# A change to a kernel

A Trainium2 kernel in Tile for eight cores. Each change is traced through the code before it is run; then its result is given, and at the end why.

## The reference

~~~python
import numpy as np
import jax
import jax.numpy as jnp
def _softmax(x, axis=-1):
    return jax.nn.softmax(x, axis=axis)
def _gelu(x):
    return jax.nn.gelu(x, approximate=True)
def _silu(x):
    return jax.nn.silu(x)
def _sigmoid(x):
    return jax.nn.sigmoid(x)
def _layernorm(x, axis=-1, eps=1e-05):
    m = jnp.mean(x, axis=axis, keepdims=True)
    v = jnp.var(x, axis=axis, keepdims=True)
    return (x - m) / jnp.sqrt(v + eps)
def _scatter_add(tgt, idx, src, axis=0):
    return tgt.at[idx].add(src)
def _segment_sum(src, seg, n):
    return jax.ops.segment_sum(src, seg, n)
kernel_name = 'mk_recurrent_d1_jaxref_r4_894da2'
def setup_float32(seed: int=0):
    np.random.seed(seed)
    _w = jnp.asarray
    def _L0_attn_setup():
        import jax, jax.numpy as jnp
        import numpy as np
        HIDDEN = 512
        KEY = 512
        EPS = 1e-05
        key = jax.random.key(0)
        k1, k2, k3 = jax.random.split(key, 3)
        B, S = (4, 512)
        x = jax.random.normal(k1, (B, S, HIDDEN), dtype=jnp.float32)
        bq = 1.0 / np.sqrt(HIDDEN)
        qkv = jax.random.uniform(k2, (HIDDEN, KEY * 3), minval=-bq, maxval=bq, dtype=jnp.float32)
        bo = 1.0 / np.sqrt(KEY)
        o_proj = jax.random.uniform(k3, (KEY, HIDDEN), minval=-bo, maxval=bo, dtype=jnp.float32)
        gamma = jnp.ones((HIDDEN,), dtype=jnp.float32)
        beta = jnp.zeros((HIDDEN,), dtype=jnp.float32)
        return {'x': x, 'qkv': qkv, 'o_proj': o_proj, 'gamma': gamma, 'beta': beta}
    _L0_attn_in = _L0_attn_setup()
    def _L0_ffn_setup():
        import jax, jax.numpy as jnp
        import numpy as np
        from jax import lax
        E = 8
        K = 2
        D = 512
        H = 352
        NS = 2
        B, T = (2, 512)
        EPS = 1e-20
        HS = H * NS
        def _silu(v):
            return v * jax.nn.sigmoid(v)
        key = jax.random.key(0)
        ks = jax.random.split(key, 8)
        s = 0.02
        return {'x': jax.random.normal(ks[0], (B, T, D), jnp.float32), 'router_w': jax.random.normal(ks[1], (E, D), jnp.float32) * 0.006, 'wg': jax.random.normal(ks[2], (E, D, H), jnp.float32) * s, 'wu': jax.random.normal(ks[3], (E, D, H), jnp.float32) * s, 'wd': jax.random.normal(ks[4], (E, H, D), jnp.float32) * s, 'sg': jax.random.normal(ks[5], (D, HS), jnp.float32) * s, 'su': jax.random.normal(ks[6], (D, HS), jnp.float32) * s, 'sd': jax.random.normal(ks[7], (HS, D), jnp.float32) * s}
    _L0_ffn_in = _L0_ffn_setup()
    _d = {'L0_attn_x': _L0_attn_in['x'], 'L0_attn_qkv': _L0_attn_in['qkv'], 'L0_attn_o_proj': _L0_attn_in['o_proj'], 'L0_attn_gamma': _L0_attn_in['gamma'], 'L0_attn_beta': _L0_attn_in['beta'], 'L0_ffn_router_w': _L0_ffn_in['router_w'], 'L0_ffn_wg': _L0_ffn_in['wg'], 'L0_ffn_wu': _L0_ffn_in['wu'], 'L0_ffn_wd': _L0_ffn_in['wd'], 'L0_ffn_sg': _L0_ffn_in['sg'], 'L0_ffn_su': _L0_ffn_in['su'], 'L0_ffn_sd': _L0_ffn_in['sd']}
    _x0 = _d['L0_attn_x']
    _d['L0_attn_x'] = jax.random.normal(jax.random.fold_in(jax.random.key(0), 1), (4, 1024, 512), dtype=_x0.dtype)
    del _x0
    return _d
def reference_float32(L0_attn_x, L0_attn_qkv, L0_attn_o_proj, L0_attn_gamma, L0_attn_beta, L0_ffn_router_w, L0_ffn_wg, L0_ffn_wu, L0_ffn_wd, L0_ffn_sg, L0_ffn_su, L0_ffn_sd):
    def _L0_attn_ref(x, qkv, o_proj, gamma, beta):
        import jax, jax.numpy as jnp
        import numpy as np
        HIDDEN = 512
        KEY = 512
        EPS = 1e-05
        residual = x
        mu = jnp.mean(x, axis=-1, keepdims=True)
        var = jnp.mean((x - mu) ** 2, axis=-1, keepdims=True)
        x_norm = (x - mu) / jnp.sqrt(var + EPS) * gamma + beta
        q = x_norm @ qkv[:, :KEY]
        k = x_norm @ qkv[:, KEY:2 * KEY]
        v = x_norm @ qkv[:, 2 * KEY:]
        scale = 1.0 / jnp.sqrt(jnp.float32(KEY))
        scores = jnp.einsum('bsk,btk->bst', q, k) * scale
        S_len = x.shape[1]
        causal = jnp.tril(jnp.ones((S_len, S_len), dtype=bool))
        scores = jnp.where(causal[None], scores, -jnp.inf)
        attn = jax.nn.softmax(scores, axis=-1)
        out = attn @ v
        out = out @ o_proj
        return out + residual
    def _L0_ffn_ref(x, router_w, wg, wu, wd, sg, su, sd):
        import jax, jax.numpy as jnp
        import numpy as np
        from jax import lax
        E = 8
        K = 2
        D = 512
        H = 352
        NS = 2
        B, T = (2, 512)
        EPS = 1e-20
        HS = H * NS
        def _silu(v):
            return v * jax.nn.sigmoid(v)
        b, t, d = x.shape
        xf = x.reshape(b * t, d)
        n = xf.shape[0]
        gates = jax.nn.softmax(xf @ router_w.T, axis=-1)
        topv, topi = lax.top_k(gates, K)
        masked = jnp.zeros_like(gates).at[jnp.arange(n)[:, None], topi].set(topv)
        masked = masked / (masked.sum(axis=-1, keepdims=True) + EPS)
        def step(acc, p):
            wg_e, wu_e, wd_e, g_e = p
            y = _silu(xf @ wg_e) * (xf @ wu_e) @ wd_e
            return (acc + y * g_e[:, None], None)
        routed, _ = lax.scan(step, jnp.zeros_like(xf), (wg, wu, wd, masked.T))
        shared = _silu(xf @ sg) * (xf @ su) @ sd
        return (routed + shared).reshape(b, t, d)
    x = L0_attn_x
    xn = _layernorm(x, axis=-1)
    s = _L0_attn_ref(xn, L0_attn_qkv, L0_attn_o_proj, L0_attn_gamma, L0_attn_beta)
    g = _silu(_L0_ffn_ref(xn, L0_ffn_router_w, L0_ffn_wg, L0_ffn_wu, L0_ffn_wd, L0_ffn_sg, L0_ffn_su, L0_ffn_sd))
    x = x + s * g
    return x
_drawn_inputs = setup_float32
def setup_float32(seed=0):
    import zlib
    import numpy as np
    out = dict(_drawn_inputs(seed))
    spreads = {'L0_attn_gamma': (1.0, 0.6), 'L0_attn_beta': (0.0, 0.8)}
    factors = {'L0_attn_qkv': 8.0,
     'L0_attn_o_proj': 8.0,
     'L0_ffn_router_w': 4.543,
     'L0_ffn_wg': 3.986,
     'L0_ffn_wu': 3.902,
     'L0_ffn_wd': 3.905}
    for name, (base, spread) in spreads.items():
        noise = np.random.default_rng([zlib.crc32(name.encode()), seed]).standard_normal(out[name].shape)
        drawn = base * np.exp(spread * noise) if base else spread * noise
        out[name] = jnp.asarray(drawn.astype(out[name].dtype))
    for name, factor in factors.items():
        out[name] = (out[name] * factor).astype(out[name].dtype)
    return out
def setup_inputs():
    return {k: jnp.asarray(v).astype(jnp.bfloat16) for k, v in setup_float32(0).items()}
def reference(**inputs):
    out = reference_float32(**{k: v.astype(jnp.float32) for k, v in inputs.items()})
    return jax.tree.map(lambda v: v.astype(jnp.bfloat16), out)
~~~

## The kernel

This version passes the check below. Parts that the changes do not touch are left out, as marked.

~~~python
import numpy as np
import concourse.bass as bass
import concourse.tile as tile
from concourse import mybir
from concourse.libnrt import (
    PhysicalAddress,
    get_dma_mask_from_physical,
    logical_to_physical_core_id,
)
from concourse.masks import make_identity
BF = mybir.dt.bfloat16
FH = mybir.dt.float16
F32 = mybir.dt.float32
I32 = mybir.dt.int32
U32 = mybir.dt.uint32
ALU = mybir.AluOpType
ACT = mybir.ActivationFunctionType
AX = mybir.AxisListType.X
PSUM = bass.MemoryType.PSUM
P = 128
D = 512
KT = 4
E = 8
H = 352
HS = 704
NJ = 4
EPS = 1e-5
NEG = -1e30
SCALE = 1.0 / float(np.sqrt(512.0))
HT = [(0, 128), (128, 128), (256, 96)]
C = 168
NS = C * E
DX = D + E
CR = C - 64
NY = (E + E // 2) * P
ST = [(i * 128, min(128, HS - i * 128)) for i in range(6)]
WB = 5
def input_shard_spec():
    return {"L0_attn_x": (("core_a", "core_b"), None, None)}
def kernel(tc, ins, outs):
# ... lines 41 to 44 left out
    sp, act, dve, pool, pe = nc.sync, nc.scalar, nc.vector, nc.gpsimd, nc.tensor
# ... lines 46 to 50 left out
    sel_tab = nc.inline_tensor(
        np.stack([np.tile(np.float32([[SCALE, 0.0, 1.0, 0.0]]), (P, 1)), np.tile(np.float32([[0.0, 1.0, 0.0, 1.0]]), (P, 1))])
# ... lines 53 to 56 left out
    xd = nc.dram_tensor("xn_rows", [NJ * P, DX], FH)
    yd = nc.dram_tensor("yd_slots", [NY + 1, D], BF)
    with (
        tc.sbuf_pool(name="const", bufs=1) as cp,
        tc.sbuf_pool(name="work", bufs=2) as wp,
        tc.tile_pool(name="ps1", bufs=8, space=PSUM) as ps1,
        tc.manual_schedule(engines={mybir.EngineType.PE, mybir.EngineType.Activation, mybir.EngineType.DVE}),
    ):
        def bank(shape, dt=F32):
            return ps1.tile(shape, dt, name="bank", tag="mm")
        fins = [cp.tile([P, D], BF, name=f"fin{j}") for j in range(NJ)]
        sg = cp.tile([P, KT, HS], BF, name="sg", tag="L0")
        su = cp.tile([P, KT, HS], BF, name="su", tag="L1")
        sd = cp.tile([P, 6, D], BF, name="sd", tag="L2")
        hS = cp.tile([P, 6, NJ * P], BF, name="hS", tag="L3")
        with tc.manual_schedule():
            wz = cp.tile([P, D], BF, name="wz")
            dve.memset(wz[:], 1.0)
            zt = cp.tile([P, DX], FH, name="zt")
            dve.memset(zt[:], 0.0)
            rw_sb = cp.tile([E, D], BF, name="rw_sb")
            act.dma_start(out=rw_sb[:], in_=ins["L0_ffn_router_w"][:, :])
            gam = cp.tile([P, KT], BF, name="gam")
            bet = cp.tile([P, KT], BF, name="bet")
            sel = cp.tile([P, 4], F32, name="sel")
            hsel = cp.tile([P, 1], F32, name="hsel")
            xv = x[0].rearrange("(j h p) d -> h p j d", j=NJ, h=2, p=P)
            x_own = [cp.tile([P, D], BF, name=f"x_own{j}") for j in range(NJ)]
            x_oth = cp.tile([P, NJ, D], BF, name="x_oth")
            wl = cp.tile([P, KT, D], BF, name="wl", tag="d4")
            wks = cp.tile([P, D], BF, name="wks")
            wos = cp.tile([P, KT, P], BF, name="wos")
            SA = 3 * P
            def load_shared(dst, name, c0, c1):
                sp.dma_start(out=dst[:, :, c0:c1], in_=ins[name][:, c0:c1].rearrange("(k p) h -> p k h", p=P))
            for j in range(NJ):
# ... lines 93 to 110 left out
            for e in range(E):
                wg.append(cp.tile([P, KT, H], BF, name="wg_", tag="wg", bufs=WB))
                wu.append(cp.tile([P, KT, H], BF, name="wu_", tag="wu", bufs=WB))
                wd.append(cp.tile([P, 3, D], BF, name="wd_", tag="wd", bufs=WB))
            def load_expert(e):
                d = sp.dma_start(out=wg[e][:], in_=ins["L0_ffn_wg"][e].rearrange("(k p) h -> p k h", p=P))
                if e == 1:
                    tc.add_manual_dep(d.ins, rows0.ins.name, mybir.DependencyInfo(mybir.DependencyClass.Sync, mybir.DependencyReason.DATA),
                                      reason="rows first")
                sp.dma_start(out=wu[e][:], in_=ins["L0_ffn_wu"][e].rearrange("(k p) h -> p k h", p=P))
                sp.dma_start(out=wd[e][:, 0:2, :], in_=ins["L0_ffn_wd"][e, 0:256, :].rearrange("(k p) h -> p k h", p=P))
                sp.dma_start(out=wd[e][0:96, 2, :], in_=ins["L0_ffn_wd"][e, 256:352, :])
            idb = cp.tile([P, P], BF, name="idb")
            make_identity(nc, idb[:])
            idh = cp.tile([P, P], FH, name="idh")
            dve.tensor_copy(idh[:], idb[:])
            mhalf = cp.tile([P, NJ], F32, name="mhalf")
            pool.memset(mhalf[:], -0.5)
            ones = cp.tile([P, P], BF, name="ones")
            pool.memset(ones[:], 1.0)
            ioe_i = cp.tile([P, E], I32, name="ioe_i")
            pool.iota(ioe_i[:], pattern=[[1, E]], base=0, channel_multiplier=0)
            rid_i = cp.tile([P, NJ], I32, name="rid_i")
            pool.iota(rid_i[:], pattern=[[P, NJ]], base=1, channel_multiplier=1)
            tri = cp.tile([P, P], BF, name="tri")
            pool.memset(tri[:], 1.0)
            pool.affine_select(out=tri[:], in_=tri[:], compare_op=ALU.is_gt, fill=0.0,
                               base=0, pattern=[[1, P]], channel_multiplier=-1)
            xs = cp.tile([P, NJ, DX], FH, name="xs")
            rid = cp.tile([P, NJ], FH, name="rid")
            pool.tensor_copy(rid[:], rid_i[:])
            iot_i = cp.tile([P, D], I32, name="iot_i", tag="a4")
            pool.iota(iot_i[:], pattern=[[1, D]], base=0, channel_multiplier=0)
            iot = cp.tile([P, D], FH, name="iot")
            pool.tensor_copy(iot[:], iot_i[:])
            ioe = cp.tile([P, E], F32, name="ioe")
            ioc = cp.tile([P, E], F32, name="ioc")
            dve.tensor_copy(ioe[:], ioe_i[:])
            dve.tensor_scalar(out=ioc[:], in0=ioe[:], scalar1=float(P), scalar2=None, op0=ALU.mult)
            iod = cp.tile([P, E], F32, name="iod")
            dve.tensor_scalar(out=iod[:], in0=ioe[:], scalar1=-64.0, scalar2=float(E * P - CR), op0=ALU.mult, op1=ALU.add)
            def transp(dst, src, ident, dt, eng):
                pt = bank([P, KT, P], dt)
                for k in range(KT):
                    pe.transpose(pt[:, k, :], src[:, k * P : (k + 1) * P], ident)
                if eng == "v":
                    dve.tensor_copy(dst, pt[:])
                else:
                    act.copy(dst, pt[:])
            def spin(n):
                pz = bank([P, D])
                for i in range(n):
                    pe.matmul(pz[:], lhsT=wz[:, 0:P], rhs=wz[:], start=True, stop=True)
            xn = xs[:, :, 0:D]
            gates = xs[:, :, D : D + E]
            rwT = cp.tile([P, KT, E], BF, name="rwT")
# ... lines 167 to 171 left out
            xrT = cp.tile([P, KT, NJ * P], BF, name="xrT", tag="a4")
# ... lines 173 to 182 left out
            sumw = cp.tile([P, E], F32, name="sumw")
            act.copy(sumw[:], plg[:, NJ, :])
            mv = cp.tile([P, 2, NJ, 2], F32, name="mv")
            ve = cp.tile([P, NJ], F32, name="ve")
            r1 = cp.tile([P, NJ], F32, name="r1")
            ve2 = cp.tile([P, 2, NJ], F32, name="ve2")
            rr = cp.tile([P, 2, NJ], F32, name="rr")
            nb = cp.tile([P, 2, NJ], F32, name="nb")
            def stats(w, j, src):
                st = wp.tile([P, 6], F32, name="st", bufs=4)
                dve.bn_stats(st[:], src)
                dve.bn_aggr(mv[:, w, j, :], st[:])
            def norm1(h):
                s2 = slice(2 * h, 2 * h + 2)
                dve.tensor_scalar(out=ve[:, s2], in0=mv[:, 0, s2, 1], scalar1=EPS, scalar2=None, op0=ALU.add)
                pool.tensor_tensor(out=r1[:, s2], in0=ve[:, s2], in1=mhalf[:, 0:2], op=ALU.pow)
            def xnorm(j):
                dve.tensor_scalar(out=xn[:, j, :], in0=x_own[j][:], scalar1=mv[:, 0, j, 0:1], scalar2=r1[:, j : j + 1],
                                  op0=ALU.subtract, op1=ALU.mult)
            def norm2(w):
                pool.tensor_scalar(out=ve2[:, w], in0=mv[:, w, :, 1], scalar1=1.0 + EPS, scalar2=EPS * EPS, op0=ALU.mult, op1=ALU.add)
                pool.tensor_tensor(out=rr[:, w], in0=ve2[:, w], in1=mhalf[:], op=ALU.pow)
# ... lines 205 to 213 left out
            xnT = cp.tile([P, KT, NJ * P], FH, name="xnT", tag="b4")
            def xn_t(j):
                transp(xnT[:, :, j * P : (j + 1) * P], xn[:, j, :], idh[:], FH, "s")
            wlT = cp.tile([P, KT, D], BF, name="wlT", tag="c4")
            def wl_t(t):
                transp(wlT[:, :, t * P : (t + 1) * P], wl[:, t, :], idb[:], BF, "s")
# ... lines 220 to 223 left out
            SH = [P, NJ, E]
            lg = cp.tile(SH, F32, name="lg")
            lg2 = cp.tile(SH, F32, name="lg2")
            nmr = cp.tile([P, NJ], F32, name="nmr")
# ... lines 228 to 233 left out
            top = cp.tile([P, NJ, 8], F32, name="top")
            idx = cp.tile([P, NJ, 8], U32, name="idx")
# ... lines 236 to 239 left out
            ev = cp.tile(SH, F32, name="ev")
            ex = cp.tile(SH, F32, name="ex")
            dve.tensor_tensor(out=ev[:], in0=lg[:], in1=top[:, :, 0:1].broadcast_to(SH), op=ALU.subtract)
            idf = cp.tile([P, 2, NJ], F32, name="idf")
            dve.tensor_copy(idf[:].rearrange("p s j -> p j s"), idx[:, :, 0:2])
            oh = cp.tile([P, 2, NJ, E], F32, name="oh")
# ... lines 246 to 249 left out
            mm_ = cp.tile(SH, BF, name="mm_")
            dve.tensor_tensor(out=mm_[:], in0=oh[:, 0], in1=oh[:, 1], op=ALU.add)
            def up_half(w, i, g=None, c=None):
                o, n = ST[i]
                g = bank([P, D]) if g is None else g
                c = c or slice(0, D)
                for k in range(KT):
                    pe.matmul(g[0:n, c], lhsT=w[:, k, o : o + n], rhs=xnT[:, k, c], start=(k == 0), stop=(k == KT - 1))
                return g
            def up_act(i, g):
                n = ST[i][1]
                sl = wp.tile([P, D], BF, name="sl")
                act.activation(sl[0:n, :], g[0:n, :], ACT.Silu)
                return sl
            def up_mul(i, sl, u):
                n = ST[i][1]
                dve.tensor_tensor(out=hS[0:n, i, :], in0=sl[0:n, :], in1=u[0:n, :], op=ALU.mult)
            def shared_up(i):
                g = up_half(sg, i)
                sl = up_act(i, g)
                up_mul(i, sl, up_half(su, i))
# ... lines 271 to 290 left out
            sgu = cp.tile([P, KT, P], BF, name="sgu")
            ssum = cp.tile([P, NJ], F32, name="ssum")
            den = cp.tile([P, NJ], F32, name="den")
            ovf = cp.tile(SH, F32, name="ovf")
            sf = cp.tile([P, 2, NJ], F32, name="sf")
            slotg = cp.tile([P, 2, NJ], I32, name="slotg")
            exm = cp.tile(SH, F32, name="exm")
            dve.tensor_tensor(out=exm[:], in0=ex[:], in1=mm_[:], op=ALU.mult)
            dve.tensor_reduce(out=ssum[:], in_=ex[:], axis=AX, op=ALU.add)
            rk = cp.tile(SH, F32, name="rk")
# ... lines 301 to 315 left out
            cmx = cp.tile([P, 1], F32, name="cmx")
            flag = cp.tile([P, 1], I32, name="flag")
            for j in range(NJ):
                pe.matmul(pcn[:], lhsT=ones[:], rhs=mm_[:, j, :], start=(j == 0), stop=(j == NJ - 1))
            sp.dma_start(out=xd.ap().rearrange("(j p) d -> p j d", p=P), in_=xs[:])
            load_expert(0)
            oneh = [cp.tile([P, E // 2, NJ, C], FH, name="oneh", tag="xhT")]
            pidx = [bank([P, E + E // 2])]
            idxs = cp.tile([P, E + E // 2], I32, name="idxs")
            xm = [cp.tile([P, DX], FH, name=f"xm{e}") for e in range(E)]
            xr = [cp.tile([P, DX], FH, name=f"xr{q}") for q in range(E // 2)]
            def onehot(e):
                for j in range(NJ):
                    dve.tensor_scalar(out=oneh[e // 4][:, e % 4, j, :], in0=iot[:, 0:C], scalar1=rk[:, j, e : e + 1], scalar2=None, op0=ALU.is_equal)
            def slot_rows(q):
                for e in (2 * q, 2 * q + 1):
                    for j in range(NJ):
                        pe.matmul(pidx[-1][:, e : e + 1], lhsT=oneh[e // 4][:, e % 4, j, 0:P], rhs=rid[:, j : j + 1], start=(j == 0), stop=(j == NJ - 1))
                for b in range(2):
                    h = slice(64 * b, 64 * b + 64)
                    for j in range(NJ):
                        pe.matmul(pidx[-1][h, E + q : E + q + 1], lhsT=oneh[q // 2][:, 2 * (q % 2) + b, j, CR:C], rhs=rid[:, j : j + 1],
                                  start=(j == 0), stop=(j == NJ - 1))
            def slot_index(q0, q1):
                for c in (slice(2 * q0, 2 * q1), slice(E + q0, E + q1)):
                    dve.tensor_scalar(out=idxs[:, c], in0=pidx[-1][:, c], scalar1=-1.0, scalar2=0.0, op0=ALU.add, op1=ALU.max)
            last_load = [None]
            def load_xe(q):
                for dst, c in ((xm[2 * q], 2 * q), (xm[2 * q + 1], 2 * q + 1), (xr[q], E + q)):
                    last_load[0] = pool.indirect_dma_start(
                        out=dst[:], out_offset=None, in_=xd.ap(),
                        in_offset=bass.IndirectOffsetOnAxis(ap=idxs[:, c : c + 1], axis=0),
                        bounds_check=NJ * P - 1)
# ... lines 349 to 356 left out
            mask = cp.tile([P, 2 * P], BF, name="mask")
# ... lines 358 to 360 left out
            def xhat(w, j):
                if w == 0 or j % 2 == 0:
                    src = x_own[j][:] if w == 0 else x_oth[:, j, :]
                    act.activation(xh[:, 2 * j + w, :], src, ACT.Identity, scale=rr[:, w, j : j + 1], bias=nb[:, w, j : j + 1])
                else:
                    pool.tensor_scalar(out=xh[:, 2 * j + 1, :], in0=x_oth[:, j, :], scalar1=mv[:, 1, j, 0:1], scalar2=rr[:, 1, j : j + 1],
                                       op0=ALU.subtract, op1=ALU.mult)
# ... lines 368 to 370 left out
            gamf = cp.tile([P, KT], F32, name="gamf")
            betf = cp.tile([P, KT], F32, name="betf")
            fac = cp.tile([P, KT], F32, name="fac")
            mrg = cp.tile([P, KT, P], BF, name="mrg")
            mine = cp.tile([P, KT + 1, P], FH, name="mine")
            wvo = cp.tile([P, KT, P], FH, name="wvo")
            brep = cp.tile([P, KT, P], FH, name="brep")
            every = cp.tile([P, 8, KT + 1, P], FH, name="every")
# ... lines 379 to 382 left out
            slot_index(0, 2)
            load_xe(0)
            rows0 = last_load[0]
            load_xe(1)
            wl_t(3)
            shared_up(3)
            pk = bank([P, KT, P], BF)
            for k in range(KT):
                pe.transpose(pk[:, k, :], wks[:, k * P : (k + 1) * P], idb[:])
# ... lines 392 to 394 left out
            xh = cp.tile([P, 2 * NJ, D], FH, name="xh", tag="xh")
# ... lines 396 to 399 left out
            sl5 = wp.tile([P, D], BF, name="sl")
# ... lines 401 to 412 left out
            oneh.append(cp.tile([P, E // 2, NJ, C], FH, name="onehb"))
            dve.tensor_scalar(out=mask[:, P:], in0=mask[:, P:], scalar1=hsel[:], scalar2=None, op0=ALU.add)
            acc = cp.tile([P, NJ, D], BF, name="acc")
            def shared_down(j):
                py = bank([P, D])
                for i, (_, n) in enumerate(ST):
                    o = P - n
                    pe.matmul(py[:], lhsT=hS[o:P, i, j * P : (j + 1) * P], rhs=sd[o:P, i, :],
                              start=(i == 0), stop=(i == len(ST) - 1))
                act.activation(acc[:, j, :], py[:], ACT.Copy, scale=0.5)
# ... lines 423 to 441 left out
        fw = cp.tile([P, KT, HS], BF, name="fw", tag="L0")
        fd = cp.tile([P, 6, D], BF, name="fd", tag="L2")
        fh = cp.tile([P, 6, D], BF, name="fh", tag="L3")
        ctr = cp.tile([P, 1], F32, name="ctr")
        gse = cp.tile([P, NJ, E], F32, name="gse")
        gcol = cp.tile([P, NJ], F32, name="gcol")
        over = nc.values_load(flag[0:1, 0:1], min_val=0, max_val=1)
        with tc.If(over != 0):
# ... lines 450 to 452 left out
            with tc.For_i(0, E, 1) as ei:
# ... lines 454 to 462 left out
                for i, (o, n) in enumerate(HT):
# ... lines 464 to 467 left out
                    sl = wp.tile([P, D], BF, name="sl")
                    act.activation(sl[0:n, :], g[0:n, :], ACT.Silu)
                    dve.tensor_tensor(out=fh[0:n, i, :], in0=sl[0:n, :], in1=u[0:n, :], op=ALU.mult)
                for j in range(NJ):
# ... lines 472 to 475 left out
                    dve.scalar_tensor_tensor(out=acc[:, j, :], in0=py[:], scalar=gcol[:, j : j + 1], in1=acc[:, j, :],
                                             op0=ALU.mult, op1=ALU.add)
        with tc.manual_schedule():
            gm = [cp.tile([P, 1], F32, name=f"gm{e}") for e in range(E)]
            gr = [cp.tile([P, 1], F32, name=f"gr{q}") for q in range(E // 2)]
            xeT = [cp.tile([P, KT, 2, C], FH, name="xeT", tag="xeT", bufs=3) for q in range(E // 2)]
            for e in range(1, WB):
                load_expert(e)
            land = [cp.tile([P, 7, D], BF, name=f"land{j}", tag=f"L{j}") for j in range(NJ)]
            def xpose(e):
                transp(xeT[e // 2][:, :, e % 2, 0:P], xm[e], idh[:], FH, "s" if e % 2 else "v")
                dve.tensor_copy(gm[e][:], xm[e][:, D + e : D + e + 1])
            def xposer(q):
                pt = bank([P, KT, P], FH)
                for k in range(KT):
                    pe.transpose(pt[:, k, :], xr[q][:, k * P : (k + 1) * P], idh[:])
                dve.tensor_copy(xeT[q][:, :, :, P:C], pt[:].rearrange("p k (b s) -> p k b s", b=2)[:, :, :, P - CR :])
                for b in range(2):
                    h = slice(64 * b, 64 * b + 64)
                    dve.tensor_copy(gr[q][h, :], xr[q][h, D + 2 * q + b : D + 2 * q + b + 1])
            hTs = {}
            def expert_up(e):
                hT = hTs[e] = wp.tile([P, 3, C], BF, name="hT", bufs=4)
                for i, (o, n) in enumerate(HT):
                    gu = bank([P, 2, C])
                    for s, w in ((0, wg[e]), (1, wu[e])):
                        for k in range(KT):
                            pe.matmul(gu[0:n, s, :], lhsT=w[:, k, o : o + n], rhs=xeT[e // 2][:, k, e % 2, :],
                                      start=(k == 0), stop=(k == KT - 1))
                    sl = wp.tile([P, C], BF, name="sle")
                    act.activation(sl[0:n, :], gu[0:n, 0, :], ACT.Silu)
                    dve.tensor_tensor(out=hT[0:n, i, :], in0=sl[0:n, :], in1=gu[0:n, 1, :], op=ALU.mult)
            def evac(out, py, g, eng):
                if eng == "v":
                    dve.tensor_scalar(out=out, in0=py, scalar1=g, scalar2=None, op0=ALU.mult)
                else:
                    act.activation(out, py, ACT.Copy, scale=g)
            yr = {}
            def down_main(e):
                rows = yd.ap()[e * P : (e + 1) * P, :]
                if e < E - 1:
                    py = bank([P, D])
                    for i, (o, n) in enumerate(HT):
                        pe.matmul(py[:], lhsT=hTs[e][0:n, i, 0:P], rhs=wd[e][0:n, i, :], start=(i == 0), stop=(i == 2))
                    y = wp.tile([P, D], BF, name="ym")
                    evac(y[:], py[:], gm[e][:], "s" if e % 2 else "v")
                    pool.dma_start(out=rows, in_=y[:])
                    return
                for c, eng in ((slice(0, D // 2), "v"), (slice(D // 2, D), "s")):
                    py = bank([P, D // 2])
                    for i, (o, n) in enumerate(HT):
                        pe.matmul(py[:], lhsT=hTs[e][0:n, i, 0:P], rhs=wd[e][0:n, i, c], start=(i == 0), stop=(i == 2))
                    y = cp.tile([P, D // 2], BF, name="yl" + eng)
                    evac(y[:], py[:], gm[e][:], eng)
                    sp.dma_start(out=rows[:, c], in_=y[:])
            def down_rest(q):
                py = bank([P, D])
                for i, (o, n) in enumerate(HT):
                    for b in range(2):
                        pe.matmul(py[64 * b : 64 * b + 64, :], lhsT=hTs[2 * q + b][0:n, i, CR:C], rhs=wd[2 * q + b][0:n, i, :],
                                  start=(i == 0), stop=(i == 2))
                yr[q] = wp.tile([P, D], BF, name="yr")
                evac(yr[q][:], py[:], gr[q][:], "v")
                pool.dma_start(out=yd.ap()[(E + q) * P : (E + q + 1) * P, :], in_=yr[q][:])
            xhT = cp.tile([P, KT, 2 * NJ * P], FH, name="xhT", tag="xhT")
            xg = cp.tile([P, KT, NJ * P], FH, name="xg", tag="c4")
            q2 = cp.tile([P, KT, NJ * P], FH, name="q2", tag="e4")
            xb = cp.tile([P, NJ, D], FH, name="xb", tag="d4")
            A = [dict() for _ in range(NJ)]
            def xhat_t(t):
                transp(xhT[:, :, t * P : (t + 1) * P], xh[:, t, :], idh[:], FH, "v" if t % 4 >= 2 else "s")
            def queries(k):
                xho = xhT[:].rearrange("p k (j s q) -> p k j s q", s=2, q=P)
                dve.tensor_scalar(out=xg[:, k, :].rearrange("p (j q) -> p j q", q=P), in0=xho[:, k, :, 0, :],
                                  scalar1=gamf[:, k : k + 1], scalar2=betf[:, k : k + 1], op0=ALU.mult, op1=ALU.add)
            def q2proj(t):
                pq = bank([P, D])
                for k in range(KT):
                    pe.matmul(pq[:], lhsT=every[:, 2 * t, k, :], rhs=xg[:, k, :],
                              start=(k == 0), stop=(k == KT - 1))
                if t % 2:
                    act.activation(q2[:, t, :], pq[:], ACT.Copy, scale=gamf[:, t : t + 1])
                else:
                    dve.tensor_scalar(out=q2[:, t, :], in0=pq[:], scalar1=gamf[:, t : t + 1], scalar2=None, op0=ALU.mult)
            def residual(j):
                dve.tensor_tensor(out=xb[:, j, :].rearrange("p (r c) -> p r c", r=4), in0=xn[:, j, :].rearrange("p (r c) -> p r c", r=4),
                                  in1=every[:, 1::2, KT, :], op=ALU.add)
            def scores(j, i=None):
                W = 256 * (j + 1)
# ... lines 565 to 576 left out
            def smax(j, half=None):
                a = A[j]
                if not half:
                    a["nm"] = wp.tile([P, 2], F32, name="nm")
                for i, (sc, c0, n) in enumerate(a["sc"]):
                    if half is not None and i != half:
                        continue
                    dve.tensor_reduce(out=a["nm"][:, i : i + 1], in_=sc[:, 0:n], axis=AX, op=ALU.max, negate=True)
                if len(a["sc"]) == 2 and half != 0:
                    dve.tensor_tensor(out=a["nm"][:, 0:1], in0=a["nm"][:, 0:1], in1=a["nm"][:, 1:2], op=ALU.min)
            def sexp(j, half=None):
                a = A[j]
                if not half:
                    a["l"] = wp.tile([P, 2], F32, name="l", bufs=4)
                    a["pr"] = wp.tile([P, 8 * P], FH, name="pr")
                for i, (sc, c0, n) in enumerate(a["sc"]):
                    if half is not None and i != half:
                        continue
                    act.activation(a["pr"][:, c0 : c0 + n], sc[:, 0:n], ACT.Exp, bias=a["nm"][:, 0:1], accum_out=a["l"][:, i : i + 1])
            def snorm(j):
                l = A[j]["l"]
                if len(A[j]["sc"]) == 2:
                    dve.tensor_tensor(out=l[:, 0:1], in0=l[:, 0:1], in1=l[:, 1:2], op=ALU.add)
                dve.reciprocal(l[:, 0:1], l[:, 0:1])
            def ptrans(j):
                a = A[j]
                a["pT"] = bank([P, 8 * P], FH)
                for t in range(2 * (j + 1)):
                    pe.transpose(a["pT"][:, t * P : (t + 1) * P], a["pr"][:, t * P : (t + 1) * P], idh[:])
            def pcopy(j, on_dve=False):
                a = A[j]
                W = 256 * (j + 1)
                a["pTs"] = wp.tile([P, 8 * P], FH, name="pTs")
                (dve.tensor_copy if on_dve else act.copy)(a["pTs"][:, 0:W], a["pT"][:, 0:W])
            def context(j, ks=range(KT)):
                a = A[j]
                nk = 2 * (j + 1)
                a["pc"] = bank([P, KT, P])
                for k in ks:
                    for t in range(nk):
                        pe.matmul(a["pc"][:, k, :], lhsT=xh[:, t, k * P : (k + 1) * P], rhs=a["pTs"][:, t * P : (t + 1) * P],
                                  start=(t == 0), stop=(t == nk - 1))
            def ccopy(j, ks=slice(0, KT)):
                a = A[j]
                n = ks.stop - ks.start
                c = wp.tile([P, n, P], FH, name=f"ctx{n}")
                act.copy(c[:], a["pc"][:, ks])
                a.setdefault("ctx", []).extend(c[:, i, :] for i in range(n))
            def oproj(j):
                a = A[j]
                a["po"] = bank([P, D])
                for k in range(KT):
                    pe.matmul(a["po"][:], lhsT=a["ctx"][k], rhs=every[:, 1::2, k, :], start=(k == 0), stop=(k == KT - 1))
            def oadd(j):
                dve.scalar_tensor_tensor(out=xb[:, j, :], in0=A[j]["po"][:], scalar=A[j]["l"][:, 0:1], in1=xb[:, j, :],
                                         op0=ALU.mult, op1=ALU.add)
            gy = [cp.tile([P, D], BF, name=f"gy{j}") for j in range(2)]
            def gather(j, s):
                if j < 2 and s:
                    pool.indirect_dma_start(
                        out=gy[j][:], out_offset=None, in_=yd.ap(),
                        in_offset=bass.IndirectOffsetOnAxis(ap=slotg[:, s, j : j + 1], axis=0), bounds_check=NY)
                    return
                pool.indirect_dma_start(
                    out=acc[:, j, :], out_offset=None, in_=yd.ap(),
                    in_offset=bass.IndirectOffsetOnAxis(ap=slotg[:, s, j : j + 1], axis=0),
                    bounds_check=NY, compute_op=ALU.add)
            def gadd(j):
                dve.tensor_tensor(out=acc[:, j, :], in0=acc[:, j, :], in1=gy[j][:], op=ALU.add)
            def silu(j):
                A[j]["gg"] = wp.tile([P, D], FH, name="gg")
                act.activation(A[j]["gg"][:], acc[:, j, :], ACT.Silu, scale=2.0)
            def tanh(j):
                A[j]["th"] = wp.tile([P, D], FH, name="th")
                act.activation(A[j]["th"][:], acc[:, j, :], ACT.Tanh)
            def tmul(j):
                dve.tensor_tensor(out=xb[:, j, :], in0=xb[:, j, :], in1=acc[:, j, :], op=ALU.mult)
            def tfinal(j):
                g = wp.tile([P, D], FH, name="gg")
                dve.scalar_tensor_tensor(out=g[:], in0=A[j]["th"][:], scalar=1.0, in1=xb[:, j, :], op0=ALU.add, op1=ALU.mult)
                dve.tensor_tensor(out=fins[j][:], in0=g[:], in1=x_own[j][:], op=ALU.add)
            def prefinal(j):
                dve.tensor_tensor(out=xb[:, j, :], in0=xb[:, j, :], in1=A[j]["gg"][:], op=ALU.mult)
                dve.tensor_tensor(out=xb[:, j, :], in0=xb[:, j, :], in1=x_own[j][:], op=ALU.add)
            def sfinal(j):
                gg = A[j]["gg"]
                dve.scalar_tensor_tensor(out=gg[:], in0=A[j]["po"][:], scalar=A[j]["l"][:, 0:1], in1=gg[:], op0=ALU.mult, op1=ALU.mult)
                dve.tensor_tensor(out=fins[j][:], in0=gg[:], in1=xb[:, j, :], op=ALU.add)
            def silu_table():
                act.activation(idxs[:, 0:1].bitcast(F32), zt[:, 0:1], ACT.Silu)
            xpose(0)
            xpose(1)
            xposer(0)
# ... lines 670 to 682 left out
            pidx.append(bank([P, E + E // 2]))
            slot_rows(2)
            slot_rows(3)
            slot_index(2, 4)
            load_xe(2)
            load_xe(3)
            down_main(0)
            load_expert(5)
            xpose(2)
            xpose(3)
            xposer(1)
# ... lines 694 to 706 left out
            xpose(4)
            xpose(5)
            xposer(2)
# ... lines 710 to 720 left out
            xpose(6)
            xpose(7)
            xposer(3)
# ... lines 724 to 826 left out
~~~

## The check

Each version is built for the chip and then run in the instruction-level simulator with its race detector on. The run must end, and the outputs must be finite and agree with the reference within bounds. A version can fail by a data race, a semaphore race, a deadlock, NaN or inf, wrong values, a read of memory that it has not written, or a refusal by the build. The simulator fills memory that was never written with NaN and refuses most reads of bytes that still belong to an earlier tile. Tile gives a tile its slot at its first write; tiles of one tag take their slots in the order in which the code first writes them, while other ready work may be reordered; a deadlock over slots is found when the kernel is built.

## Change 1, to the kernel above

~~~diff
--- before.py
+++ after.py
@@ -13,6 +13,7 @@
 F32 = mybir.dt.float32
 I32 = mybir.dt.int32
 U32 = mybir.dt.uint32
+U16 = mybir.dt.uint16
 ALU = mybir.AluOpType
 ACT = mybir.ActivationFunctionType
 AX = mybir.AxisListType.X
@@ -30,7 +31,8 @@
 HT = [(0, 128), (128, 128), (256, 96)]
 C = 168
 NS = C * E
-DX = D + E
+NT = 4 * P
+CS = (C - P + 15) // 16
 CR = C - 64
 NY = (E + E // 2) * P
 ST = [(i * 128, min(128, HS - i * 128)) for i in range(6)]
@@ -54,7 +56,6 @@
     hsel_tab = nc.inline_tensor(
         np.stack([np.full((P, 1), NEG, np.float32), np.zeros((P, 1), np.float32)])
     )
-    xd = nc.dram_tensor("xn_rows", [NJ * P, DX], FH)
     yd = nc.dram_tensor("yd_slots", [NY + 1, D], BF)
     with (
         tc.sbuf_pool(name="const", bufs=1) as cp,
@@ -72,7 +73,7 @@
         with tc.manual_schedule():
             wz = cp.tile([P, D], BF, name="wz")
             dve.memset(wz[:], 1.0)
-            zt = cp.tile([P, DX], FH, name="zt")
+            zt = cp.tile([P, D], FH, name="zt")
             dve.memset(zt[:], 0.0)
             rw_sb = cp.tile([E, D], BF, name="rw_sb")
             act.dma_start(out=rw_sb[:], in_=ins["L0_ffn_router_w"][:, :])
@@ -113,10 +114,7 @@
                 wu.append(cp.tile([P, KT, H], BF, name="wu_", tag="wu", bufs=WB))
                 wd.append(cp.tile([P, 3, D], BF, name="wd_", tag="wd", bufs=WB))
             def load_expert(e):
-                d = sp.dma_start(out=wg[e][:], in_=ins["L0_ffn_wg"][e].rearrange("(k p) h -> p k h", p=P))
-                if e == 1:
-                    tc.add_manual_dep(d.ins, rows0.ins.name, mybir.DependencyInfo(mybir.DependencyClass.Sync, mybir.DependencyReason.DATA),
-                                      reason="rows first")
+                sp.dma_start(out=wg[e][:], in_=ins["L0_ffn_wg"][e].rearrange("(k p) h -> p k h", p=P))
                 sp.dma_start(out=wu[e][:], in_=ins["L0_ffn_wu"][e].rearrange("(k p) h -> p k h", p=P))
                 sp.dma_start(out=wd[e][:, 0:2, :], in_=ins["L0_ffn_wd"][e, 0:256, :].rearrange("(k p) h -> p k h", p=P))
                 sp.dma_start(out=wd[e][0:96, 2, :], in_=ins["L0_ffn_wd"][e, 256:352, :])
@@ -131,14 +129,19 @@
             ioe_i = cp.tile([P, E], I32, name="ioe_i")
             pool.iota(ioe_i[:], pattern=[[1, E]], base=0, channel_multiplier=0)
             rid_i = cp.tile([P, NJ], I32, name="rid_i")
-            pool.iota(rid_i[:], pattern=[[P, NJ]], base=1, channel_multiplier=1)
+            pool.iota(rid_i[:], pattern=[[-P, NJ]], base=NT, channel_multiplier=-1)
+            am_i = cp.tile([P, 2, P], I32, name="am_i")
+            am = cp.tile([P, 2, P], FH, name="am")
+            for i, c in enumerate((0, CR)):
+                pool.iota(am_i[:, i, :], pattern=[[1, P]], base=2 * P - c, channel_multiplier=-1)
+            dve.tensor_scalar(out=am_i[:], in0=am_i[:], scalar1=15, scalar2=None, op0=ALU.bitwise_and)
+            dve.tensor_scalar(out=am[:], in0=am_i[:], scalar1=0.0, scalar2=None, op0=ALU.is_equal)
             tri = cp.tile([P, P], BF, name="tri")
             pool.memset(tri[:], 1.0)
             pool.affine_select(out=tri[:], in_=tri[:], compare_op=ALU.is_gt, fill=0.0,
                                base=0, pattern=[[1, P]], channel_multiplier=-1)
-            xs = cp.tile([P, NJ, DX], FH, name="xs")
-            rid = cp.tile([P, NJ], FH, name="rid")
-            pool.tensor_copy(rid[:], rid_i[:])
+            gw = cp.tile([P, NJ, E + 2], FH, name="gw")
+            pool.tensor_copy(gw[:, :, E], rid_i[:])
             iot_i = cp.tile([P, D], I32, name="iot_i", tag="a4")
             pool.iota(iot_i[:], pattern=[[1, D]], base=0, channel_multiplier=0)
             iot = cp.tile([P, D], FH, name="iot")
@@ -161,8 +164,8 @@
                 pz = bank([P, D])
                 for i in range(n):
                     pe.matmul(pz[:], lhsT=wz[:, 0:P], rhs=wz[:], start=True, stop=True)
-            xn = xs[:, :, 0:D]
-            gates = xs[:, :, D : D + E]
+            xn = cp.tile([P, NJ, D], FH, name="xn")
+            gates = gw[:, :, 0:E]
             rwT = cp.tile([P, KT, E], BF, name="rwT")
             spin(6)
             pw = bank([P, KT, E], BF)
@@ -211,7 +214,17 @@
             stats(0, 3, x_own[3][:])
             norm1(1)
             norm2(0)
-            xnT = cp.tile([P, KT, NJ * P], FH, name="xnT", tag="b4")
+            xt4 = cp.tile([P, NT + 1, KT], FH, name="xt4", tag="b4")
+            pool.memset(xt4[:, NT : NT + 1, :], 0.0)
+            xnT = xt4[:, 0:NT, :].rearrange("p t k -> p k t")
+            bm = cp.tile([P, 8], FH, name="bm")
+            br = cp.tile([P, 2, CS], FH, name="br")
+            for t, pat, o in ((bm, [[16, 8]], 0), (br, [[64, 2], [16, CS]], P - CR)):
+                pool.memset(t[:], 1.0)
+                pool.affine_select(out=t[:], in_=t[:], compare_op=ALU.is_ge, fill=0.0,
+                                   base=-o, pattern=[[-a, n] for a, n in pat], channel_multiplier=1)
+                pool.affine_select(out=t[:], in_=t[:], compare_op=ALU.is_ge, fill=0.0,
+                                   base=15 + o, pattern=pat, channel_multiplier=-1)
             def xn_t(j):
                 transp(xnT[:, :, j * P : (j + 1) * P], xn[:, j, :], idh[:], FH, "s")
             wlT = cp.tile([P, KT, D], BF, name="wlT", tag="c4")
@@ -317,35 +330,47 @@
             flag = cp.tile([P, 1], I32, name="flag")
             for j in range(NJ):
                 pe.matmul(pcn[:], lhsT=ones[:], rhs=mm_[:, j, :], start=(j == 0), stop=(j == NJ - 1))
-            sp.dma_start(out=xd.ap().rearrange("(j p) d -> p j d", p=P), in_=xs[:])
             load_expert(0)
             oneh = [cp.tile([P, E // 2, NJ, C], FH, name="oneh", tag="xhT")]
-            pidx = [bank([P, E + E // 2])]
-            idxs = cp.tile([P, E + E // 2], I32, name="idxs")
-            xm = [cp.tile([P, DX], FH, name=f"xm{e}") for e in range(E)]
-            xr = [cp.tile([P, DX], FH, name=f"xr{q}") for q in range(E // 2)]
+            pidx = [bank([P, E + E // 2, 2])]
+            gsl = cp.tile([P, E + E // 2], F32, name="gsl")
+            ix = cp.tile([P, E, 12], U16, name="ix")
+            xeT = [cp.tile([P, C, KT], FH, name="xeT", tag="xeT", bufs=E) for e in range(E)]
             def onehot(e):
                 for j in range(NJ):
                     dve.tensor_scalar(out=oneh[e // 4][:, e % 4, j, :], in0=iot[:, 0:C], scalar1=rk[:, j, e : e + 1], scalar2=None, op0=ALU.is_equal)
             def slot_rows(q):
+                def rg(e, j):
+                    return gw[:, j, e : E + 1 : E - e]
                 for e in (2 * q, 2 * q + 1):
                     for j in range(NJ):
-                        pe.matmul(pidx[-1][:, e : e + 1], lhsT=oneh[e // 4][:, e % 4, j, 0:P], rhs=rid[:, j : j + 1], start=(j == 0), stop=(j == NJ - 1))
+                        pe.matmul(pidx[-1][:, e, :], lhsT=oneh[e // 4][:, e % 4, j, 0:P], rhs=rg(e, j), start=(j == 0), stop=(j == NJ - 1))
                 for b in range(2):
                     h = slice(64 * b, 64 * b + 64)
                     for j in range(NJ):
-                        pe.matmul(pidx[-1][h, E + q : E + q + 1], lhsT=oneh[q // 2][:, 2 * (q % 2) + b, j, CR:C], rhs=rid[:, j : j + 1],
+                        pe.matmul(pidx[-1][h, E + q, :], lhsT=oneh[q // 2][:, 2 * (q % 2) + b, j, CR:C], rhs=rg(2 * q + b, j),
                                   start=(j == 0), stop=(j == NJ - 1))
-            def slot_index(q0, q1):
+            tms = {}
+            def slot_spread(q0, q1):
+                n, p = q1 - q0, pidx[-1]
+                tm = wp.tile([P, 2 * n, 8], FH, name="tm")
+                tr = wp.tile([P, n, 2, CS], FH, name="tr")
+                dve.tensor_tensor(out=tm[:], in0=bm[:].unsqueeze(1).broadcast_to([P, 2 * n, 8]),
+                                  in1=p[:, 2 * q0 : 2 * q1, 1:2].broadcast_to([P, 2 * n, 8]), op=ALU.mult)
+                for q in range(q0, q1):
+                    dve.tensor_tensor(out=tr[:, q - q0], in0=br[:], in1=p[:, E + q, 1:2].unsqueeze(1).broadcast_to([P, 2, CS]), op=ALU.mult)
+                tms[q0] = tm, tr
+            def slot_lists(q0, q1):
+                n = q1 - q0
+                tm, tr = tms[q0]
+                pw = bank([P, 2 * n, 8 + CS])
+                pe.matmul(pw[:, :, 0:8], lhsT=am[:, 0, :], rhs=tm[:], start=True, stop=True)
+                pe.matmul(pw[:, :, 8:], lhsT=am[:, 1, :], rhs=tr[:].rearrange("p q b s -> p (q b) s"), start=True, stop=True)
+                dve.tensor_scalar(out=ix[:, 2 * q0 : 2 * q1, 0 : 8 + CS], in0=pw[:], scalar1=-float(KT), scalar2=float(KT * NT), op0=ALU.mult, op1=ALU.add)
                 for c in (slice(2 * q0, 2 * q1), slice(E + q0, E + q1)):
-                    dve.tensor_scalar(out=idxs[:, c], in0=pidx[-1][:, c], scalar1=-1.0, scalar2=0.0, op0=ALU.add, op1=ALU.max)
-            last_load = [None]
-            def load_xe(q):
-                for dst, c in ((xm[2 * q], 2 * q), (xm[2 * q + 1], 2 * q + 1), (xr[q], E + q)):
-                    last_load[0] = pool.indirect_dma_start(
-                        out=dst[:], out_offset=None, in_=xd.ap(),
-                        in_offset=bass.IndirectOffsetOnAxis(ap=idxs[:, c : c + 1], axis=0),
-                        bounds_check=NJ * P - 1)
+                    dve.tensor_copy(gsl[:, c], pidx[-1][:, c, 0])
+            def load_xe(e):
+                pool.indirect_copy(xeT[e][:], xt4[:], ix[:, e, 0 : 8 + CS], True)
             onehot(0)
             onehot(1)
             up_mul(0, sl0, u0)
@@ -380,11 +405,11 @@
             shared_up(2)
             slot_rows(0)
             slot_rows(1)
-            slot_index(0, 2)
-            load_xe(0)
-            rows0 = last_load[0]
-            load_xe(1)
+            slot_spread(0, 2)
             wl_t(3)
+            slot_lists(0, 2)
+            for e in range(4):
+                load_xe(e)
             shared_up(3)
             pk = bank([P, KT, P], BF)
             for k in range(KT):
@@ -476,23 +501,9 @@
                     dve.scalar_tensor_tensor(out=acc[:, j, :], in0=py[:], scalar=gcol[:, j : j + 1], in1=acc[:, j, :],
                                              op0=ALU.mult, op1=ALU.add)
         with tc.manual_schedule():
-            gm = [cp.tile([P, 1], F32, name=f"gm{e}") for e in range(E)]
-            gr = [cp.tile([P, 1], F32, name=f"gr{q}") for q in range(E // 2)]
-            xeT = [cp.tile([P, KT, 2, C], FH, name="xeT", tag="xeT", bufs=3) for q in range(E // 2)]
             for e in range(1, WB):
                 load_expert(e)
             land = [cp.tile([P, 7, D], BF, name=f"land{j}", tag=f"L{j}") for j in range(NJ)]
-            def xpose(e):
-                transp(xeT[e // 2][:, :, e % 2, 0:P], xm[e], idh[:], FH, "s" if e % 2 else "v")
-                dve.tensor_copy(gm[e][:], xm[e][:, D + e : D + e + 1])
-            def xposer(q):
-                pt = bank([P, KT, P], FH)
-                for k in range(KT):
-                    pe.transpose(pt[:, k, :], xr[q][:, k * P : (k + 1) * P], idh[:])
-                dve.tensor_copy(xeT[q][:, :, :, P:C], pt[:].rearrange("p k (b s) -> p k b s", b=2)[:, :, :, P - CR :])
-                for b in range(2):
-                    h = slice(64 * b, 64 * b + 64)
-                    dve.tensor_copy(gr[q][h, :], xr[q][h, D + 2 * q + b : D + 2 * q + b + 1])
             hTs = {}
             def expert_up(e):
                 hT = hTs[e] = wp.tile([P, 3, C], BF, name="hT", bufs=4)
@@ -500,7 +511,7 @@
                     gu = bank([P, 2, C])
                     for s, w in ((0, wg[e]), (1, wu[e])):
                         for k in range(KT):
-                            pe.matmul(gu[0:n, s, :], lhsT=w[:, k, o : o + n], rhs=xeT[e // 2][:, k, e % 2, :],
+                            pe.matmul(gu[0:n, s, :], lhsT=w[:, k, o : o + n], rhs=xeT[e][:, :, k],
                                       start=(k == 0), stop=(k == KT - 1))
                     sl = wp.tile([P, C], BF, name="sle")
                     act.activation(sl[0:n, :], gu[0:n, 0, :], ACT.Silu)
@@ -518,7 +529,7 @@
                     for i, (o, n) in enumerate(HT):
                         pe.matmul(py[:], lhsT=hTs[e][0:n, i, 0:P], rhs=wd[e][0:n, i, :], start=(i == 0), stop=(i == 2))
                     y = wp.tile([P, D], BF, name="ym")
-                    evac(y[:], py[:], gm[e][:], "s" if e % 2 else "v")
+                    evac(y[:], py[:], gsl[:, e : e + 1], "s" if e % 2 else "v")
                     pool.dma_start(out=rows, in_=y[:])
                     return
                 for c, eng in ((slice(0, D // 2), "v"), (slice(D // 2, D), "s")):
@@ -526,7 +537,7 @@
                     for i, (o, n) in enumerate(HT):
                         pe.matmul(py[:], lhsT=hTs[e][0:n, i, 0:P], rhs=wd[e][0:n, i, c], start=(i == 0), stop=(i == 2))
                     y = cp.tile([P, D // 2], BF, name="yl" + eng)
-                    evac(y[:], py[:], gm[e][:], eng)
+                    evac(y[:], py[:], gsl[:, e : e + 1], eng)
                     sp.dma_start(out=rows[:, c], in_=y[:])
             def down_rest(q):
                 py = bank([P, D])
@@ -535,7 +546,7 @@
                         pe.matmul(py[64 * b : 64 * b + 64, :], lhsT=hTs[2 * q + b][0:n, i, CR:C], rhs=wd[2 * q + b][0:n, i, :],
                                   start=(i == 0), stop=(i == 2))
                 yr[q] = wp.tile([P, D], BF, name="yr")
-                evac(yr[q][:], py[:], gr[q][:], "v")
+                evac(yr[q][:], py[:], gsl[:, E + q : E + q + 1], "v")
                 pool.dma_start(out=yd.ap()[(E + q) * P : (E + q + 1) * P, :], in_=yr[q][:])
             xhT = cp.tile([P, KT, 2 * NJ * P], FH, name="xhT", tag="xhT")
             xg = cp.tile([P, KT, NJ * P], FH, name="xg", tag="c4")
@@ -662,11 +673,9 @@
                 gg = A[j]["gg"]
                 dve.scalar_tensor_tensor(out=gg[:], in0=A[j]["po"][:], scalar=A[j]["l"][:, 0:1], in1=gg[:], op0=ALU.mult, op1=ALU.mult)
                 dve.tensor_tensor(out=fins[j][:], in0=gg[:], in1=xb[:, j, :], op=ALU.add)
+            scr = cp.tile([P, 1], F32, name="scr")
             def silu_table():
-                act.activation(idxs[:, 0:1].bitcast(F32), zt[:, 0:1], ACT.Silu)
-            xpose(0)
-            xpose(1)
-            xposer(0)
+                act.activation(scr[:], zt[:, 0:1], ACT.Silu)
             xhat_t(0)
             xhat_t(2)
             xhat(1, 1)
@@ -680,17 +689,15 @@
             expert_up(1)
             xhat(1, 0)
             xhat(1, 2)
-            pidx.append(bank([P, E + E // 2]))
+            pidx.append(bank([P, E + E // 2, 2]))
             slot_rows(2)
             slot_rows(3)
-            slot_index(2, 4)
-            load_xe(2)
-            load_xe(3)
+            slot_spread(2, 4)
             down_main(0)
+            slot_lists(2, 4)
+            for e in range(4, E):
+                load_xe(e)
             load_expert(5)
-            xpose(2)
-            xpose(3)
-            xposer(1)
             down_main(1)
             for t in (1, 5, 3, 7):
                 xhat_t(t)
@@ -704,9 +711,6 @@
             expert_up(3)
             down_main(2)
             load_expert(7)
-            xpose(4)
-            xpose(5)
-            xposer(2)
             q2proj(2)
             down_main(3)
             down_rest(1)
@@ -718,9 +722,6 @@
             down_main(4)
             residual(2)
             residual(3)
-            xpose(6)
-            xpose(7)
-            xposer(3)
             down_main(5)
             down_rest(2)
             expert_up(6)
~~~

### Trace

1. The hunks in order.
- Constants: `U16`, `NT=512`, `CS=(168-128+15)//16=3`; `DX` and DRAM `xd` go; `zt` is `[P, D]`.
- `load_expert` loses its manual dependency.
- `rid_i` counts down; new `am_i`, `am`, `gw`; `xs` and `rid` go; `xn` is its own tile and `gates` a view of `gw`.
- `xt4` `[P, 513, 4]` takes tag `b4`, `xnT` becomes its view; new `bm`, `br`.
- The row store goes; `pidx` has two columns per group; new `gsl`, `ix`, eight `xeT`.
- `slot_spread`, `slot_lists` and an on-chip `load_xe` replace `slot_index` and the indirect DMAs.
- `xpose`, `xposer`, `gm`, `gr` go; matmuls read `xeT[e][:, :, k]`, evacuations read `gsl`, `silu_table` writes `scr`.

2. Token codes: `base=NT`, pattern `-P`, multiplier -1 give 512 - (128j + p). Token 0 gives 512, token 200 gives 312, token 511 gives 1. All are exact in fp16. An empty slot sums to 0, distinct from every token.

3. Does `gw[:, j, e : E + 1 : E - e]` select two columns? e=0: step 8, columns 0 and 8. e=3: step 5, columns 3 and 8. e=7: step 1, columns 7 and 8. So column 0 of a group is the gate and column 1 the code. Column 9 of `gw` is never written and never read. The code comes from `pool.tensor_copy(gw[:, :, E], rid_i[:])`; the gate write is in left-out lines, but the old store of `xs`, which held the gates, stood before these matmuls, so the write precedes them in program order.

4. PSUM groups in `pidx[-1]`: each expert's four matmuls finish before the next group's `start`. A later `start` clears the bank's bits but no data, as the Trainium skill's PSUM page says, and no finished group accumulates again. The rest groups write halves 0–63 and 64–127 one after the other. The bank is 12 × 2 × 4 = 96 bytes per partition, inside 2 KiB.

5. Is the spread into 16-partition lists right? `bm[p, s]` is 1 for 16s <= p <= 16s+15. `am[p, 0, q]` tests (256 + q - p) & 15, whose argument is at least 129, so it is 1 for p congruent to q mod 16. The product with `tm` puts in `pw[q, e, s]` the code of slot 16s + q%16: one nonzero term per sum. For s=0, q=0 it is slot 0; for s=7, q=15 it is slot 127.

6. The rest: slot 128+i stands at partition 64b + 24 + i. `br` has o = 128-104 = 24, so column s covers 64b+24+16s to +15. `am[:, 1]` tests q - p + 152; for p = 24+i that is q + 128 - i, so q congruent to i, and b adds 64, which leaves it unchanged. Slot 128 lands in partition 0, column 8; slot 167 (i=39) in partition 7, column 10.

7. Column 10 rows 8 to 15 are positions 168–175. For b=0 the band 56–71 picks partitions 64–71, which hold the neighbour expert's rest codes; for b=1 the band stops at 127 and the sum is 0. Do these leak? The output `xeT[e][:]` has only 168 groups of four, so 176 listed entries exceed the need by eight. Even if examined, they are legal indices. Whether the instruction takes the count from the output is not stated by the Trainium skill; the printed shapes are 168 out and 11 × 16 listed.

8. Indices: `-4*v + 2048` gives 4*token, 0 to 2044, and 2048 for empty. `xt4` has 513 × 4 = 2052 elements per partition; the last group is 2048–2051, zeroed by `pool.memset(xt4[:, NT : NT + 1, :], 0.0)`. This fits an index in elements. All values fit uint16 and are integers in fp32.

9. Layout: `xnT[p, k, t]` is `xt4[p, t, k]`, so one gathered group of four holds features k*128+p of one token. `xeT[e][:, :, k]` is then the `[128, 168]` moving operand, the same matrix as the former transposes. Empty slots now bring zeros in and a zero gate out, both finite.

10. Who writes `xt4` before the gather? `xn_t` copies tokens by ACT for j = 0..3, and the shared matmuls already read all of `xnT`; the zero row is written by Pool. Cross-engine waits are Tile's. Each Q7 core gathers its own partitions, so the stale-read warning between cores about consecutive Pool instructions has no partition crossing to bite on: `ix` comes from DVE.

11. Operand rules: `slot_spread` has one SBUF and one PSUM tensor input; `slot_lists` reads one PSUM tensor per DVE instruction and writes SBUF. No Pool operand is PSUM: `load_xe` uses `xeT`, `xt4`, `ix`. The `bitwise_and` takes integer 15 on int32; raw-bit mode takes a raw pattern, and the scalar is written as an integer rather than 15.0. How the builder encodes it is not shown.

12. Slots over tag `mm`: between `slot_rows(0)` and the last read of the first `pidx` lie only the banks of `wl_t(3)` and `pw`; in the second block those of `down_main(0)` and `pw`. Eight banks cover that, and `pw` waits only on DVE work issued earlier. `slot_lists` copies both column slices of `gsl` at once, so `down_main(0)` finds column 0 from the first block and `down_rest(q)` finds `E+q`.

13. `xeT` has bufs 8 for eight tiles, so no rotation. `load_xe(4..7)` precedes the later expert matmuls. `oneh[0]` on tag `xhT` is last read by `slot_rows(1)`, before the first `xhat_t`. Does tag `b4` pass to another tile before the second gathers? No printed line gives `b4` elsewhere; left-out ones might, with release tracked by Tile.

14. Removed waits: the `rows0` dependency only ordered expert loads behind an indirect DMA that no longer exists. `wg` slots still wait on their readers. The `xd` store and its readers go together.

15. Space: removed `xs` 4160, `xm` 8320, `xr` 4160; added `xn` 4096, `xeT` 10752 against 8064, `am_i` and `am` 1536, small masks. The total falls. `scr` is written only, by the table load, and `zt[:, 0:1]` is zeroed.

16. No fault is found in printed lines. The riskiest new access is `indirect_copy` with 16-wrapped element indices; the constants 4, 2048 and the zero row at 512 agree with it, closed by `scalar1=-float(KT), scalar2=float(KT * NT)`. The residual risk is an unstated operand rule of that instruction or the integer immediate. The forecast is a pass.

Verdict before the run: it passes the check (chance of passing: 77 in 100).

### Result

The version passed the check.

## Why change 1 passed

A near version produced NaN or inf:

~~~text
concourse.bass_interp.WorkerFailure: Worker process crashed during simulation: 1 (exit code 1), 2 (exit code 1), 3 (exit code 1), 4 (exit code 1), 5 (exit code 1), 6 (exit code 1), 7 (exit code 1), 8 (exit code 1)
Worker 1 raised bass_rust.NonfiniteError: xb_837 has 417 nonfinite elements, 0.63629150390625%
(The other workers' errors are in this exception's `raised`, and on stderr.)
~~~

From that version to this one:

~~~diff
--- before.py
+++ after.py
@@ -357,7 +357,7 @@
                 tr = wp.tile([P, n, 2, CS], FH, name="tr")
                 dve.tensor_tensor(out=tm[:], in0=bm[:].unsqueeze(1).broadcast_to([P, 2 * n, 8]),
-                                  in1=p[:, 2 * q0 : 2 * q1, 0:1].broadcast_to([P, 2 * n, 8]), op=ALU.mult)
+                                  in1=p[:, 2 * q0 : 2 * q1, 1:2].broadcast_to([P, 2 * n, 8]), op=ALU.mult)
                 for q in range(q0, q1):
-                    dve.tensor_tensor(out=tr[:, q - q0], in0=br[:], in1=p[:, E + q, 0:1].unsqueeze(1).broadcast_to([P, 2, CS]), op=ALU.mult)
+                    dve.tensor_tensor(out=tr[:, q - q0], in0=br[:], in1=p[:, E + q, 1:2].unsqueeze(1).broadcast_to([P, 2, CS]), op=ALU.mult)
                 tms[q0] = tm, tr
             def slot_lists(q0, q1):
@@ -369,5 +369,5 @@
                 dve.tensor_scalar(out=ix[:, 2 * q0 : 2 * q1, 0 : 8 + CS], in0=pw[:], scalar1=-float(KT), scalar2=float(KT * NT), op0=ALU.mult, op1=ALU.add)
                 for c in (slice(2 * q0, 2 * q1), slice(E + q0, E + q1)):
-                    dve.tensor_copy(gsl[:, c], pidx[-1][:, c, 1])
+                    dve.tensor_copy(gsl[:, c], pidx[-1][:, c, 0])
             def load_xe(e):
                 pool.indirect_copy(xeT[e][:], xt4[:], ix[:, e, 0 : 8 + CS], True)
~~~

The change could most easily have broken in the order of the two columns that `slot_rows` sums. `gw[:, j, e : E + 1 : E - e]` yields column `e`, the gate, then column `E`, the code `512 - token`, so `pidx` holds gate in 0 and code in 1. The passing lines agree: `slot_spread` reads `1:2`, and `slot_lists` copies `pidx[-1][:, c, 0]` into `gsl`. Token 0 then gives index 4\*0, token 511 gives 2044, and an empty slot gives 2048, the row zeroed in `xt4`.

The near version swapped both reads. The lists were then built from gates, so an index was 2048 - 4\*gate: if gates lie in 0 to 1, near 2044 to 2048 for every slot, in bounds but the wrong tokens. Each expert output was scaled by a code of up to 512 instead of a gate. Those rows go through `yd` into `acc`, and `acc`, or its Silu, multiplies `xb`, an `FH` tile whose largest finite value is 65504. The message names `xb_837`: 417 of 65536 elements, one `[P, D]` slice. Overflow in such a product is likely; the message names no instruction. The deciding rule is in the code: the slice order of `rg` must match the column each reader takes.

The trace in hindsight. Step 3 decided the case, with its order of "column 0 of a group is the gate and column 1 the code"; steps 5 and 8 carried that code into lists and indices. The run settles the doubts left open in steps 7, 11 and 16: `indirect_copy` with 168 groups out and 11 × 16 listed, and the integer `scalar1=15`, are accepted by builder and simulator. The chip was not run. Step 3 (the gate writes) and step 13 (later users of tag `b4`) rested in part on left-out lines.

To carry over. When one matmul gathers two quantities through a stepped slice, work out which column the slice puts first, for the first and last index, and check every reader of the result against it.
